# Last head group of the final token quarter: order of value projection, attention, scores and output projection on the PE, with the matching order of value evacuation and softmax on the Vector engine

A Trainium2 kernel in raw Bass, reviewed for correctness before it was run.

## The reference

~~~python
import numpy as np
import jax
import jax.numpy as jnp
def _softmax(x, axis=-1):
    return jax.nn.softmax(x, axis=axis)
def _gelu(x):
    return jax.nn.gelu(x, approximate=True)
def _silu(x):
    return jax.nn.silu(x)
def _sigmoid(x):
    return jax.nn.sigmoid(x)
def _layernorm(x, axis=-1, eps=1e-05):
    m = jnp.mean(x, axis=axis, keepdims=True)
    v = jnp.var(x, axis=axis, keepdims=True)
    return (x - m) / jnp.sqrt(v + eps)
def _scatter_add(tgt, idx, src, axis=0):
    return tgt.at[idx].add(src)
def _segment_sum(src, seg, n):
    return jax.ops.segment_sum(src, seg, n)
kernel_name = 'mk_adaln_ffn_d1_seqx_r8_5de5d0'
def setup_inputs(seed: int=0):
    np.random.seed(seed)
    _w = jnp.asarray
    def _rec_inputs():
        import jax
        import jax.numpy as jnp
        _rk = jax.random.key(seed)
        x = 7.22e-05 + 1 * jax.random.normal(jax.random.fold_in(_rk, 1), (32, 32, 256), jnp.float32)
        _lenS = 32 - jax.random.randint(jax.random.fold_in(_rk, 7), (32,), 0, max(1, 32 // 4) + 1, jnp.int32)
        _lenS2 = 32 - jax.random.randint(jax.random.fold_in(_rk, 8), (32,), 0, max(1, 32 // 4) + 1, jnp.int32)
        cond_2048 = 0.0061147 + 1.02565 * jax.random.normal(jax.random.fold_in(_rk, 11), (32, 256), jnp.float32)
        return (x, cond_2048)
    x, cond_2048 = _rec_inputs()
    def _L0_cond_setup():
        import jax, jax.numpy as jnp
        import numpy as np
        DIM = 256
        H = 16
        DH = 128
        INNER = H * DH
        MLP = 4 * DIM
        B, T = (2, 256)
        EPS = 1e-06
        def _ln(x):
            mu = jnp.mean(x, axis=-1, keepdims=True)
            var = jnp.var(x, axis=-1, keepdims=True)
            return (x - mu) * jax.lax.rsqrt(var + EPS)
        key = jax.random.key(seed)
        ks = jax.random.split(key, 12)
        s = 0.02
        return {'x': jax.random.normal(ks[0], (B, T, DIM), jnp.float32), 'timestep_embed': jax.random.normal(ks[1], (B, DIM), jnp.float32), 'ada_w': jax.random.normal(ks[2], (DIM, 6 * DIM), jnp.float32) * s, 'ada_b': jnp.zeros((6 * DIM,), jnp.float32), 'qkv_w': jax.random.normal(ks[3], (DIM, 3 * INNER), jnp.float32) * s, 'qkv_b': jnp.zeros((3 * INNER,), jnp.float32), 'out_w': jax.random.normal(ks[4], (INNER, DIM), jnp.float32) * s, 'out_b': jnp.zeros((DIM,), jnp.float32), 'ffn_w1': jax.random.normal(ks[5], (DIM, MLP), jnp.float32) * s, 'ffn_b1': jnp.zeros((MLP,), jnp.float32), 'ffn_w2': jax.random.normal(ks[6], (MLP, DIM), jnp.float32) * s, 'ffn_b2': jnp.zeros((DIM,), jnp.float32)}
    _L0_cond_all = _L0_cond_setup()
    _L0_cond_in = {k: v for k, v in _L0_cond_all.items() if k in ('ada_w', 'ada_b', 'qkv_w', 'qkv_b', 'out_w', 'out_b', 'ffn_w1', 'ffn_b1', 'ffn_w2', 'ffn_b2')}
    del _L0_cond_all
    def _L0_ffn_setup():
        import jax, jax.numpy as jnp
        import numpy as np
        EPS = 1e-08
        def _rmsnorm(x, g):
            return g * (x * jax.lax.rsqrt(jnp.mean(x * x, axis=-1, keepdims=True) + EPS))
        def _act_quant(x):
            scale = 127.0 / jnp.clip(jnp.max(jnp.abs(x), axis=-1, keepdims=True), 0.0001, None)
            y = jnp.clip(jnp.round(x * scale), -128, 127) / scale
            return x + jax.lax.stop_gradient(y - x)
        def _ternary_quant(w):
            s = jnp.mean(jnp.abs(w))
            wq = jnp.round(jnp.tanh(w / (s + EPS))) * jnp.arctanh(s)
            return w + jax.lax.stop_gradient(wq - w)
        def _linear_bit(x, w, g):
            xq = _act_quant(_rmsnorm(x, g))
            wq = _ternary_quant(w)
            return jnp.einsum('bsd,od->bso', xq, wq)
        key = jax.random.key(seed)
        k = jax.random.split(key, 4)
        B, S, D, H = (4, 256, 256, 1024)
        std_up = float(np.sqrt(2.0 / (D + H)))
        std_dn = float(np.sqrt(2.0 / (H + D)))
        return {'x': jax.random.normal(k[0], (B, S, D), dtype=jnp.float32), 'w1': jax.random.normal(k[1], (H, D), dtype=jnp.float32) * std_up, 'g1': jnp.ones((D,), dtype=jnp.float32), 'w2': jax.random.normal(k[2], (H, D), dtype=jnp.float32) * std_up, 'g2': jnp.ones((D,), dtype=jnp.float32), 'w3': jax.random.normal(k[3], (D, H), dtype=jnp.float32) * std_dn, 'g3': jnp.ones((H,), dtype=jnp.float32)}
    _L0_ffn_all = _L0_ffn_setup()
    _L0_ffn_in = {k: v for k, v in _L0_ffn_all.items() if k in ('w1', 'g1', 'w2', 'g2', 'w3', 'g3')}
    del _L0_ffn_all
    return {'x': x, 'cond_2048': cond_2048, 'L0_cond_ada_w': _L0_cond_in['ada_w'], 'L0_cond_ada_b': _L0_cond_in['ada_b'], 'L0_cond_qkv_w': _L0_cond_in['qkv_w'], 'L0_cond_qkv_b': _L0_cond_in['qkv_b'], 'L0_cond_out_w': _L0_cond_in['out_w'], 'L0_cond_out_b': _L0_cond_in['out_b'], 'L0_cond_ffn_w1': _L0_cond_in['ffn_w1'], 'L0_cond_ffn_b1': _L0_cond_in['ffn_b1'], 'L0_cond_ffn_w2': _L0_cond_in['ffn_w2'], 'L0_cond_ffn_b2': _L0_cond_in['ffn_b2'], 'L0_ffn_w1': _L0_ffn_in['w1'], 'L0_ffn_g1': _L0_ffn_in['g1'], 'L0_ffn_w2': _L0_ffn_in['w2'], 'L0_ffn_g2': _L0_ffn_in['g2'], 'L0_ffn_w3': _L0_ffn_in['w3'], 'L0_ffn_g3': _L0_ffn_in['g3']}
def reference(x, cond_2048, L0_cond_ada_w, L0_cond_ada_b, L0_cond_qkv_w, L0_cond_qkv_b, L0_cond_out_w, L0_cond_out_b, L0_cond_ffn_w1, L0_cond_ffn_b1, L0_cond_ffn_w2, L0_cond_ffn_b2, L0_ffn_w1, L0_ffn_g1, L0_ffn_w2, L0_ffn_g2, L0_ffn_w3, L0_ffn_g3):
    import jax
    import jax.numpy as jnp
    def _L0_cond_ref(x, timestep_embed, ada_w, ada_b, qkv_w, qkv_b, out_w, out_b, ffn_w1, ffn_b1, ffn_w2, ffn_b2):
        import jax, jax.numpy as jnp
        import numpy as np
        DIM = 256
        H = 16
        DH = 128
        INNER = H * DH
        MLP = 4 * DIM
        B, T = (2, 256)
        EPS = 1e-06
        def _ln(x):
            mu = jnp.mean(x, axis=-1, keepdims=True)
            var = jnp.var(x, axis=-1, keepdims=True)
            return (x - mu) * jax.lax.rsqrt(var + EPS)
        Bc, Tc, D = x.shape
        ada = (timestep_embed @ ada_w + ada_b)[:, None, :]
        shift1, scale1, gate1, shift2, scale2, gate2 = jnp.split(ada, 6, axis=-1)
        x1 = _ln(x) * (1.0 + scale1) + shift1
        qkv = (x1 @ qkv_w + qkv_b).reshape(Bc, Tc, 3, H, DH)
        q, k, v = (qkv[:, :, 0], qkv[:, :, 1], qkv[:, :, 2])
        scale = DH ** (-0.5)
        attn = jnp.einsum('bthd,bshd->bhts', q, k) * scale
        attn = jax.nn.softmax(attn, axis=-1)
        attn_out = jnp.einsum('bhts,bshd->bthd', attn, v).reshape(Bc, Tc, INNER)
        attn_out = attn_out @ out_w + out_b
        x = x + gate1 * attn_out
        x2 = _ln(x) * (1.0 + scale2) + shift2
        h = jax.nn.gelu(x2 @ ffn_w1 + ffn_b1, approximate=False)
        x = x + gate2 * (h @ ffn_w2 + ffn_b2)
        return x
    def _L0_ffn_ref(x, w1, g1, w2, g2, w3, g3):
        import jax, jax.numpy as jnp
        import numpy as np
        EPS = 1e-08
        def _rmsnorm(x, g):
            return g * (x * jax.lax.rsqrt(jnp.mean(x * x, axis=-1, keepdims=True) + EPS))
        def _act_quant(x):
            scale = 127.0 / jnp.clip(jnp.max(jnp.abs(x), axis=-1, keepdims=True), 0.0001, None)
            y = jnp.clip(jnp.round(x * scale), -128, 127) / scale
            return x + jax.lax.stop_gradient(y - x)
        def _ternary_quant(w):
            s = jnp.mean(jnp.abs(w))
            wq = jnp.round(jnp.tanh(w / (s + EPS))) * jnp.arctanh(s)
            return w + jax.lax.stop_gradient(wq - w)
        def _linear_bit(x, w, g):
            xq = _act_quant(_rmsnorm(x, g))
            wq = _ternary_quant(w)
            return jnp.einsum('bsd,od->bso', xq, wq)
        swish = jax.nn.silu(_linear_bit(x, w1, g1))
        x_v = _linear_bit(x, w2, g2)
        h = swish * x_v
        return _linear_bit(h, w3, g3)
    x = x + _L0_ffn_ref(_L0_cond_ref(x, cond_2048, L0_cond_ada_w, L0_cond_ada_b, L0_cond_qkv_w, L0_cond_qkv_b, L0_cond_out_w, L0_cond_out_b, L0_cond_ffn_w1, L0_cond_ffn_b1, L0_cond_ffn_w2, L0_cond_ffn_b2), L0_ffn_w1, L0_ffn_g1, L0_ffn_w2, L0_ffn_g2, L0_ffn_w3, L0_ffn_g3)
    return x
_drawn_inputs = setup_inputs
def setup_inputs(seed=0):
    import zlib
    import numpy as np
    out = dict(_drawn_inputs(seed))
    spreads = {'L0_cond_ada_b': (0.0, 0.1),
     'L0_cond_qkv_b': (0.0, 0.1),
     'L0_cond_out_b': (0.0, 0.1),
     'L0_cond_ffn_b1': (0.0, 0.31),
     'L0_cond_ffn_b2': (0.0, 0.1),
     'L0_ffn_g1': (1.0, 0.2),
     'L0_ffn_g2': (1.0, 0.2),
     'L0_ffn_g3': (1.0, 0.2)}
    factors = {}
    for name, (base, spread) in spreads.items():
        noise = np.random.default_rng([zlib.crc32(name.encode()), seed]).standard_normal(out[name].shape)
        drawn = base * np.exp(spread * noise) if base else spread * noise
        out[name] = jnp.asarray(drawn.astype(out[name].dtype))
    for name, factor in factors.items():
        out[name] = (out[name] * factor).astype(out[name].dtype)
    return out
~~~

## The kernel before

This version passed the check below.

Parts that the change does not touch are left out, as marked.

~~~python
from contextlib import ExitStack
import concourse.bass as bass
from concourse import mybir
F32 = mybir.dt.float32
F32R = mybir.dt.float32r
BF16 = mybir.dt.bfloat16
ALU = mybir.AluOpType
ACT = mybir.ActivationFunctionType
AX = mybir.AxisListType
P = 128
LN_EPS = 1e-6
RMS_EPS = 1e-8
QUANT_FLOOR = 1e-4
ROUND = 1.5 * 2.0 ** 23
ATANH_HALF = 0.5493061443340549
TERN_ORDER = (2, 0, 1)
FFN_STEPS = 34
class Count:
    def __init__(self, sem, start=0):
        self.sem, self.start, self.n = sem, start, 0
    def up(self, instruction):
        instruction.then_inc(self.sem, 1)
        self.n += 1
        return self.start + self.n
def adaln_bitffn(nc, x, cond, ada_w, ada_b, qkv_w, qkv_b, out_w, out_b, ffn_w1, ffn_b1, ffn_w2, ffn_b2,
                 w1, g1, w2, g2, w3, g3, out):
    NB, TB, D = x.shape
    T = NB * TB
    NT = T // P
    KD = D // P
    INNER = out_w.shape[0]
    DH = P
    H = INNER // DH
    HG = 4
    NG = H // HG
    GC = HG * DH
    MLP = ffn_w1.shape[1]
    MT = MLP // P
    BPT = P // TB
    SM_SCALE = float(DH) ** -0.5
    QT = 2 * P
    NQ = T // QT
    QB = QT // TB
    NPROJ = HG + 2
    HALVES = 2
    HW = GC // HALVES
    MC = MLP // 2
# ... lines 48 to 56 left out
    gate_rows_d = nc.dram_tensor("gate_rows_scratch", (NB, 2 * D), F32, kind="Internal").ap()
# ... lines 58 to 60 left out
    with ExitStack() as ctx:
        def sb(name, shape, dt=F32):
            return ctx.enter_context(nc.sbuf_tensor(name, shape, dt))
        def sem(name):
            return ctx.enter_context(nc.semaphore(name))
# ... lines 66 to 69 left out
        NBIAS = 6 * KD + 3 * H + MT
# ... lines 71 to 78 left out
        CH = 2 * KD * HW
        VW = KD * GC
        SLOT = HALVES * CH
# ... lines 82 to 141 left out
        TW = MLP * KD
# ... lines 143 to 178 left out
        bank = [ctx.enter_context(nc.psum_tensor(f"bank{i}", [P, 512], F32)) for i in range(8)]
# ... lines 180 to 265 left out
        out_mm = sem("out_mm")
        out_read = sem("out_read")
        gate1_read = sem("gate1_read")
        var2_ready = sem("var2_ready")
# ... lines 270 to 312 left out
        def _(sp):
# ... lines 314 to 395 left out
            with sp.Fori(0, NQ - 2) as g:
                Q = g + 1
# ... lines 398 to 406 left out
            Q = NQ - 1
# ... lines 408 to 421 left out
        def _(pe):
            def three_pass(dst, pairs, start=True, stop=True, late=None):
                hi = [(a, c) for a, b, c, d in pairs]
                left_lo = [(b, c) for a, b, c, d in pairs]
                right_lo = [(a, d) for a, b, c, d in pairs]
                seq = hi + (left_lo + right_lo if late is not None and late[0] == "rhs" else right_lo + left_lo)
                for i, (l, r) in enumerate(seq):
                    if late is not None and i == 2 * len(pairs):
# ... lines 430 to 432 left out
            def qk_unit(u, h, first=False, x1_late=None):
# ... lines 434 to 437 left out
                if h >= 2:
                    pe.wait_ge(qk_kept, 2 * HG * u + 2 * (h - 1))
                elif not first:
                    pe.wait_ge(v_kept, 2 * u - 1 + h)
                for s in range(2):
                    cols = [slice(c * CH + (s * KD + k) * HW + r * P, c * CH + (s * KD + k) * HW + (r + 1) * P)
                            for k in range(KD)]
                    mm = three_pass(proj_bank[h % 2][:, s * QT:(s + 1) * QT],
                                    [(w_hi[:, cols[k]], w_lo[:, cols[k]], x1_hi[:, k, :], x1_lo[:, k, :])
                                     for k in range(KD)], late=x1_late if s == 0 else None)
                mm.then_inc(projected, 1)
            def first_qk_unit(u, Q, first=False):
                pe.wait_ge(x1_hi_made, Q + 1)
                qk_unit(u, 0, first, ("rhs", x1_lo_made, Q + 1))
            def v_unit(u, t):
                if t == 0:
                    pe.wait_ge(vw_hi, u + 1)
# ... lines 455 to 458 left out
                three_pass(proj_bank[t][:, :],
                           [(x1_hi[:, k, tok], x1_lo[:, k, tok], w_hi[:, cols[k]], w_lo[:, cols[k]])
                            for k in range(KD)]).then_inc(projected, 1)
            def score(u, t, first=False):
                pe.wait_ge(qk_kept, 2 * HG * (u + 1))
                if not first:
# ... lines 465 to 469 left out
                mm.then_inc(scored, 1)
            def attend(u, t):
                pe.wait_ge(v_kept, 2 * u + t + 1)
                pe.wait_ge(probs_turned, BPT * (2 * u + t + 1))
# ... lines 474 to 476 left out
                mm.then_inc(attended, 1)
            def out_proj(u, t, hg):
                if t == 0:
                    pe.wait_ge(wo_hi_made, u + 1)
# ... lines 481 to 519 left out
            def tern_total(p):
                i = TERN_ORDER[p]
                pe.wait_ge(abs_ready, p + 1)
                if p == 0:
                    pe.wait_ge(gate_rows_made, 1)
                else:
                    pe.wait_ge(abs_read, p)
                pe.matmul(side[:, i:i + 1], ones[:, :], abs_sum[:, i:i + 1], start=True, stop=True).then_inc(abs_total, 1)
            def tern_turn(p):
                pe.wait_ge(tern_ready, p + 1)
                if p == 0:
                    pe.wait_ge(x1_ready, 2)
                else:
                    pe.wait_ge(tern_kept, 2 * p)
                for b in range(2):
                    dst = (wide_bank[0], turn_bank)[b][:, :].bitcast(BF16)
                    for m in range(MT):
                        c0 = b * MLP + m * P if TERN_ORDER[p] == 2 else m * D + b * P
                        src = tern[p % 2][:, c0:c0 + P]
                        mm = pe.transpose(dst[:, m * P:(m + 1) * P], src, ident_bf[:, :])
# ... lines 540 to 542 left out
            for hg in range(NG):
                for h in range(1 if hg == 0 else 0, HG):
                    qk_unit(hg, h, first=(hg == 0))
                if hg == 0:
                    x_turn(1, 1, wide_bank[0])
                v_unit(hg, 0)
                if hg == 3:
                    tern_turn(1)
                if hg >= 1:
                    for t in range(2):
                        attend(hg - 1, t)
                v_unit(hg, 1)
                if hg == 1:
                    tern_total(0)
                elif hg == 2:
                    tern_total(2)
                    tern_turn(0)
                elif hg == 3:
                    tern_turn(2)
                if hg == 0:
                    ada_cols(side, 3 * D, [ada2_in, ada2_in])
                else:
                    for t in range(2):
                        out_proj(hg - 1, t, hg - 1)
                for t in range(2):
                    score(hg, t, first=(hg == 0))
                if hg == 0:
                    gates()
                elif hg == 1:
                    tern_total(1)
            def x2_turn(b, dst=turn_bank):
# ... lines 574 to 578 left out
                mm.then_inc(x2_turned, 1)
            def ffn1(b, banks=wide_bank):
                pe.wait_ge(f1_lo_made, KD)
                pe.wait_ge(x2_hi_made, b + 1)
                for m in range(MT):
# ... lines 584 to 587 left out
                    mm = three_pass(banks[pair % 2][:, (m % 2) * QT:(m % 2 + 1) * QT],
                                    [(f1_hi[:, k, cols], f1_lo[:, k, cols], x2_hi[:, k, :], x2_lo[:, k, :])
                                     for k in range(KD)],
                                    late=("rhs", x2_lo_made, b + 1) if m == 0 else None)
                    if m % 2 == 1:
                        mm.then_inc(ffn1_mm, 1)
            def ffn2(b, t):
                pe.wait_ge(h_hi_made, (MT // 2) * (b + 1))
                pe.wait_ge(f2_lo_made, 2)
                pe.wait_ge(x2_scaled, b + 1)
                tok = slice(t * P, (t + 1) * P)
                three_pass(ffn2_bank[t][:, 0:D],
                           [(h_hi[:, m, tok], h_lo[:, m, tok], f2_hi[:, m, :], f2_lo[:, m, :])
                            for m in range(MT)],
                           late=("lhsT", h_lo_made, (MT // 2) * (b + 1)) if t == 0 else None).then_inc(ffn2_mm, 1)
            def end_ffn2(b):
                last = MT // 2 - 1
                for j in range(MT // 2):
                    pe.wait_ge(h_hi_made, (MT // 2) * b + j + 1)
                    for t in range(2):
# ... lines 608 to 610 left out
                        mm = three_pass(end_ffn2_bank[t][:, 0:D],
                                        [(h_hi[:, m, tok], h_lo[:, m, tok], f2_hi[:, m, :], f2_lo[:, m, :])
                                         for m in (2 * j, 2 * j + 1)], start=(j == 0), stop=(j == last),
                                        late=("lhsT", h_lo_made, (MT // 2) * b + j + 1) if t == 0 else None)
                        if j == last:
                            mm.then_inc(ffn2_mm, 1)
# ... lines 617 to 629 left out
                    pe.wait_ge(q_kept, 2 * b + t + 1)
                if read is not None:
                    pe.wait_ge(h_ready, 4 * b + read)
                for i in range(2):
                    for k in range(KD):
                        mm = pe.matmul(banks[i][:, :], qt_bf[:, t, i * KD + k, :], w12t[:, i, k, c * MC:(c + 1) * MC],
                                       start=(k == 0), stop=(k == KD - 1))
                mm.then_inc(z_mm, 1)
            def hq_turn(b, t, dst=turn_bank, rows=hq_bf):
                pe.wait_ge(hq_ready, 2 * b + t + 1)
                if t == 0:
                    pe.wait_ge(q_kept, 2 * b + 2)
                else:
                    pe.wait_ge(hq_kept, 2 * b + 1)
                for m in range(MT):
                    mm = pe.transpose(dst[:, :].bitcast(BF16)[:, m * P:(m + 1) * P], rows[:, m * P:(m + 1) * P],
                                      ident_bf[:, :])
                mm.then_inc(hq_turned, 1)
            def last_product(b, t, dst, rows=hqt_bf):
                pe.wait_ge(hq_kept, 2 * b + t + 1)
                for m in range(MT):
                    mm = pe.matmul(dst[:, 0:D], rows[:, m, :], w3t[:, m, :], start=(m == 0), stop=(m == MT - 1))
                mm.then_inc(last_mm, 1)
            with pe.Fori(0, NQ - 2) as g:
                u = NG * (g + 1)
                first_qk_unit(u, g + 1)
                for h in range(1, HG):
                    qk_unit(u, h)
                v_unit(u, 0)
                for t in range(2):
                    attend(u - 1, t)
                v_unit(u, 1)
                for t in range(2):
                    out_proj(u - 1, t, NG - 1)
                x_turn(g + 2, 0, wide_bank[0])
                for t in range(2):
                    score(u, t)
                for h in range(HG - 1):
                    qk_unit(u + 1, h)
                x2_turn(g)
                qk_unit(u + 1, HG - 1)
                v_unit(u + 1, 0)
                for t in range(2):
                    attend(u, t)
                v_unit(u + 1, 1)
                pe.wait_ge(x1_scaled, g + 3)
                ffn1(g)
                pe.wait_ge(out_read, 2 * (g + 1))
                for t in range(2):
                    out_proj(u, t, 0)
                for t in range(2):
                    score(u + 1, t)
                for t in range(2):
                    ffn2(g, t)
                for h in range(HG):
                    qk_unit(u + 2, h)
                v_unit(u + 2, 0)
                for t in range(2):
                    attend(u + 1, t)
                q_turn(g, 0)
                v_unit(u + 2, 1)
                pe.wait_ge(ffn2_read, 2 * g + 2)
                z_product(g, 0, 0)
                out_proj(u + 1, 0, 1)
                q_turn(g, 1)
                z_product(g, 0, 1, read=1)
                out_proj(u + 1, 1, 1)
                z_product(g, 1, 0, read=2)
                for t in range(2):
                    score(u + 2, t)
                z_product(g, 1, 1, read=3)
                for h in range(HG):
                    qk_unit(u + 3, h)
                for t in range(2):
                    v_unit(u + 3, t)
                hq_turn(g, 0)
                for t in range(2):
                    attend(u + 2, t)
                pe.wait_ge(h_ready, 4 * g + 4)
                last_product(g, 0, wide_bank[0])
                for t in range(2):
                    out_proj(u + 2, t, 2)
                score(u + 3, 0)
                hq_turn(g, 1)
                score(u + 3, 1)
                last_product(g, 1, wide_bank[1])
            a, b = NQ - 2, NQ - 1
            for hg in range(NG):
                u = NG * b + hg
                if hg == 0:
                    first_qk_unit(u, b)
                for h in range(1 if hg == 0 else 0, HG):
                    qk_unit(u, h)
                    if hg == 1 and h == HG - 2:
                        x2_turn(a)
                v_unit(u, 0)
                for t in range(2):
                    attend(u - 1, t)
                v_unit(u, 1)
                if hg == 1:
                    ffn1(a)
                    pe.wait_ge(out_read, 2 * b)
                elif hg == 2:
                    for t in range(2):
                        ffn2(a, t)
                for t in range(2):
                    out_proj(u - 1, t, (hg - 1) % NG)
                for t in range(2):
                    score(u, t)
            q_turn(a, 0)
            pe.wait_ge(ffn2_read, 2 * b)
            for c in range(2):
                z_product(a, 0, c, late_z_banks[c])
            q_turn(a, 1)
            for t in range(2):
                attend(u, t)
            for t in range(2):
                out_proj(u, t, NG - 1)
            for c in range(2):
                z_product(a, 1, c, late_z_banks[c], read=c + 1)
            x2_turn(b, end_x2_bank)
            ffn1(b, end_ffn1_bank)
            end_ffn2(b)
            for t in range(2):
                hq_turn(a, t, rows=late_hq)
                last_product(a, t, late_last_bank[t], late_hqt)
                if t == 0:
                    q_turn(b, 0, end_q_bank)
                    z_product(b, 0, 0, end_z_banks[0])
                    pe.wait_ge(ffn2_read, 2 * b + 2)
                    z_product(b, 0, 1, end_z_banks[1])
                    q_turn(b, 1, end_q_bank)
                    for c in range(2):
                        z_product(b, 1, c, end_z_banks[c], read=c + 1)
            pe.wait_ge(hq_kept, 2 * b)
            hq_turn(b, 0)
            pe.wait_ge(out_ready, 2 * b - 1)
            last_product(b, 0, late_last_bank[0])
            pe.wait_ge(hq_kept, 2 * b + 1)
            for i in range(2):
                if i == 0:
                    pe.wait_ge(hq_ready, 2 * b + 2)
                else:
                    pe.wait_ge(last_half_ready, 1)
                for m in range(MT // 2):
                    c0 = (i * MT // 2 + m) * P
                    mm = pe.transpose(end_half_bank[i][:, 0:D].bitcast(BF16)[:, m * P:(m + 1) * P], hq_bf[:, c0:c0 + P],
                                      ident_bf[:, :])
                mm.then_inc(hq_turned, 1)
            pe.wait_ge(out_ready, 2 * b)
            for m in range(MT):
                if m == 0:
                    pe.wait_ge(hq_kept, 2 * b + 2)
                elif m == MT // 2:
                    pe.wait_ge(last_half_kept, 1)
                mm = pe.matmul(late_last_bank[1][:, 0:D], late_hqt[:, m, :], w3t[:, m, :], start=(m == 0),
                               stop=(m == MT - 1))
            mm.then_inc(last_mm, 1)
        @block.vector
        def _(dve):
            own = Count(startup_steps)
            def after(n):
                dve.wait_ge(startup_steps, n)
            dve.wait_ge(ident_made, 2)
            dve.tensor_copy(ident_bf[:, :], ident[:, :]).then_inc(ident_bf_made, 1)
            def x_stats(i):
                dve.wait_ge(x_in[i], 16)
                for t in (2 * i, 2 * i + 1):
                    n = own.up(dve.bn_stats(bn[:, t, :], xin[:, t, :]))
                for t in (2 * i, 2 * i + 1):
                    after(n)
                    n = own.up(dve.bn_aggr(mv[:, t, :], bn[:, t, :]))
                after(n)
                dve.tensor_scalar(var_eps[:, 2 * i:2 * i + 2], mv[:, 2 * i:2 * i + 2, 1], LN_EPS, None,
                                  ALU.add).then_inc(var_ready, 1)
            def x_norm(Q, slot, col):
                dve.wait_ge(rstd_ready, Q + 1)
                for t in range(2):
                    dve.tensor_scalar(xn[:, 2 * slot + t, :].unsqueeze(1), xin[:, bass.ds(2 * Q + t, 1), :],
                                      mv[:, col + t, 0:1], rstd[:, col + t:col + t + 1], ALU.subtract,
                                      ALU.mult).then_inc(xn_ready, 1)
            def x1_condition(Q, j):
                return ada_t[:, j:j + KD, bass.ds(Q * QB, QB)].unsqueeze(3).broadcast_to([P, KD, QB, TB])
            def x1_place(place):
                return x1[:, :, place * QT:(place + 1) * QT].rearrange("p k (b t) -> p k b t", b=QB)
            def x1_scale(Q, src, place):
                dve.wait_ge(x_turned, Q + 1)
                s4 = src[:, :].rearrange("p (k b t) -> p k b t", k=KD, b=QB)
                dve.tensor_tensor(x1_place(place), s4, x1_condition(Q, KD), ALU.mult).then_inc(x1_scaled, 1)
            def x1_shift(Q, place):
                dve.wait_ge(x1_scaled, Q + 1)
                dve.tensor_tensor(x1_place(place), x1_place(place), x1_condition(Q, 0), ALU.add).then_inc(x1_ready, 1)
            def x1_split(Q, place):
                src = x1[:, :, place * QT:(place + 1) * QT]
                dve.tensor_copy(x1_hi[:, :, :], src).then_inc(x1_hi_made, 1)
                dve.wait_ge(x1_hi_made, Q + 1)
                dve.tensor_tensor(x1_lo[:, :, :], src, x1_hi[:, :, :].bitcast(F32), ALU.subtract).then_inc(x1_lo_made, 1)
            def ada_columns(i, src):
                dve.wait_ge(ada_mm, i + 1)
                dst = ada_t[:, 2 * KD * i:2 * KD * (i + 1), :]
                first = 3 * KD * i
                n = own.up(dve.tensor_tensor(
                    dst, src[:, 0:2 * KD * NB].rearrange("p (j b) -> p j b", j=2 * KD),
                    bias_cols[:, first:first + 2 * KD].unsqueeze(2).broadcast_to([P, 2 * KD, NB]), ALU.add))
# ... lines 834 to 841 left out
            def split_v(u, first=False):
# ... lines 843 to 845 left out
                dve.tensor_copy(w_hi[:, SLOT:], w_stage[:, SLOT:]).then_inc(vw_hi, 1)
            def split_wo(u):
                dve.wait_ge(wo_in, 16 * (u + 1))
                dve.wait_ge(out_mm, 2 * u)
# ... lines 850 to 867 left out
            def tern_make(p):
# ... lines 869 to 873 left out
                dve.scalar_tensor_tensor(dst, tern_stage[i], thr[:, i, 0:1], dst, ALU.is_gt,
                                         ALU.subtract).then_inc(tern_ready, 1)
            def keep_v(u, hg, t, first=False):
                dve.wait_ge(projected, NPROJ * u + HG + t + 1)
                if not first:
# ... lines 879 to 935 left out
            for t in range(2):
                keep_v(0, 0, t, first=True)
            split_v(1)
            ada_columns(1, wide_bank[1])
# ... lines 940 to 947 left out
            for t in range(2):
                keep_v(1, 1, t)
            split_v(2)
            tern_thresholds(0)
# ... lines 952 to 959 left out
            for t in range(2):
                keep_v(2, 2, t)
            split_v(3)
            tern_thresholds(2)
# ... lines 964 to 970 left out
            for t in range(2):
                keep_v(3, 3, t)
            dve.wait_ge(x1_ready, 2)
            x1_split(1, 1)
# ... lines 975 to 982 left out
            def residual(b, steps):
                dve.wait_ge(gate1_in, 16 * BPT * (b + 1))
                dve.wait_ge(out_mm, 2 * NG * (b + 1))
                for t in range(2):
                    dve.tensor_tensor(xa[:, t, :], out_bank[:, t * D:(t + 1) * D], out_b_row[:, :], ALU.add).then_inc(
                        out_read, 1)
                for t in range(2):
                    dve.wait_ge(out_read, 2 * b + t + 1)
                    dve.tensor_tensor(xa[:, t, :], xa[:, t, :], gate1[:, t, :], ALU.mult).then_inc(gate1_read, 1)
                for t in range(2):
# ... lines 993 to 1012 left out
            def end_residual(b, steps, xa, product):
                dve.wait_ge(out_mm, 2 * NG * (b + 1))
                for t in range(2):
                    dve.tensor_tensor(product[:, t, :], out_bank[:, t * D:(t + 1) * D], gate1[:, t, :],
                                      ALU.mult).then_inc(out_read, 1)
                dve.wait_ge(end_base_made, 2)
                for t in range(2):
                    dve.wait_ge(out_read, 2 * b + t + 1)
                    n = steps.up(dve.tensor_tensor(xa[:, t, :], xa[:, t, :], product[:, t, :], ALU.add))
                for t in range(2):
# ... lines 1023 to 1093 left out
            def hidden_max(b, t, steps, h_sb=h_sb, weighted=None, end=False):
# ... lines 1095 to 1101 left out
                if weighted is None:
                    dve.wait_ge(g3_in, 16)
                    n = steps.up(dve.tensor_tensor(h, h, g3_row[:, :], ALU.mult))
                    ffn_after(n)
                else:
                    dve.wait_ge(h_weighted, weighted)
                n = steps.up(dve.tensor_reduce(hamax[:, t:t + 1], h, AX.X, ALU.max, apply_absolute_value=True))
# ... lines 1109 to 1133 left out
            with dve.Fori(0, NQ - 2) as g:
# ... lines 1135 to 1138 left out
                split_v(u)
                split_wo(u - 1)
                for t in range(2):
                    softmax_norm(u - 1, t)
# ... lines 1143 to 1149 left out
                for t in range(2):
                    keep_v(u, 0, t)
                split_v(u + 1)
                residual(g, steps)
# ... lines 1154 to 1165 left out
                for t in range(2):
                    at_low(u, t)
                keep_v(u + 1, 1, 0)
                for j in range(MT // 2):
                    h_high(g, j)
                keep_v(u + 1, 1, 1)
                split_v(u + 2)
                split_wo(u + 1)
                for t in range(2):
                    softmax_shift(u + 1, t)
                for t in range(2):
                    ffn_residual(g, t)
                    softmax_norm(u + 1, t)
                maxima = [quantise_max(g, t, steps) for t in range(2)]
                for t in range(2):
                    quantise_round(g, t, steps, maxima[t])
                for t in range(2):
                    at_low(u + 1, t)
                for c in range(HALVES):
                    split_qk(u + 3, c)
                keep_v(u + 2, 2, 0)
                hidden(g, 0, 0)
                keep_v(u + 2, 2, 1)
                hidden(g, 0, 1)
                split_wo(u + 2)
                hidden(g, 1, 0)
                softmax_shift(u + 2, 0)
                split_v(u + 3)
                softmax_shift(u + 2, 1)
                hidden(g, 1, 1)
                hidden_round(g, 0, steps, hidden_max(g, 0, steps))
                for t in range(2):
                    softmax_norm(u + 2, t)
                maximum = hidden_max(g, 1, steps)
                for t in range(2):
                    at_low(u + 2, t)
                hidden_round(g, 1, steps, maximum)
                split_qk(u + 4, 0)
                split_qk(u + 4, 1)
                for t in range(2):
                    keep_v(u + 3, 3, t)
                dve.wait_ge(projected, NPROJ * (u + NG))
                dve.wait_ge(x1_ready, g + 3)
                x1_split(g + 2, 0)
                for t in range(2):
                    output(g, t, wide_bank[t])
            assert steps.n == FFN_STEPS, steps.n
            a, b = NQ - 2, NQ - 1
            u = NG * b
            steps = Count(ffn_steps, FFN_STEPS * a)
            for t in range(2):
                softmax_shift(u - 1, t)
            split_v(u)
            split_wo(u - 1)
            for t in range(2):
                softmax_norm(u - 1, t)
            for c in range(HALVES):
                split_qk(u + 1, c)
            for t in range(2):
                at_low(u - 1, t)
            for t in range(2):
                keep_v(u, 0, t)
            split_v(u + 1)
            residual(a, steps)
            for t in range(2):
                softmax_shift(u, t)
            for t in range(2):
                x2_norm(a, t)
            split_wo(u)
            for t in range(2):
                softmax_norm(u, t)
            x2_scale(a)
            x2_low(a)
            for c in range(HALVES):
                split_qk(u + 2, c)
            for t in range(2):
                at_low(u, t)
            keep_v(u + 1, 1, 0)
            for j in range(MT // 2):
                h_high(a, j)
            keep_v(u + 1, 1, 1)
            split_v(u + 2)
            split_wo(u + 1)
            for t in range(2):
                softmax_shift(u + 1, t)
            for t in range(2):
                softmax_norm(u + 1, t)
            for c in range(HALVES):
                split_qk(u + 3, c)
            for t in range(2):
                at_low(u + 1, t)
            for t in range(2):
                keep_v(u + 2, 2, t)
            split_v(u + 3)
            split_wo(u + 2)
            for t in range(2):
                ffn_residual(a, t)
            for t in range(2):
                softmax_shift(u + 2, t)
            for t in range(2):
                softmax_norm(u + 2, t)
            maxima = [quantise_max(a, t, steps) for t in range(2)]
            for t in range(2):
                at_low(u + 2, t)
            for t in range(2):
                quantise_round(a, t, steps, maxima[t])
            for t in range(2):
                keep_v(u + 3, 3, t)
            u = u + 3
            for t in range(2):
                softmax_shift(u, t)
            split_wo(u)
            for t in range(2):
                softmax_norm(u, t)
            hidden(a, 0, 0, late_z_banks[0], late_h)
            for t in range(2):
                at_low(u, t)
            hidden(a, 0, 1, late_z_banks[1], late_h)
            end_residual(b, steps, late_xa, xn2)
            for t in range(2):
                x2_norm(b, t, late_xa)
            x2_scale(b, end_x2_bank)
            x2_low(b)
            for j in range(MT // 2):
                m = slice(2 * j, 2 * j + 2)
                if j < 2:
                    hidden(a, 1, j, late_z_banks[j], late_h)
                h_high(b, j)
                dve.wait_ge(h_hi_made, (MT // 2) * b + j + 1)
                dve.tensor_tensor(h_lo[:, m, :], hf[:, m, :], h_hi[:, m, :].bitcast(F32), ALU.subtract).then_inc(h_lo_made, 1)
            hidden_round(a, 0, steps, hidden_max(a, 0, steps, late_h, 1), late_h)
            end_ffn_residual(b, 0, late_xa)
            maxima = [quantise_max(b, 0, steps, late_xa), None]
            end_ffn_residual(b, 1, late_xa)
            quantise_round(b, 0, steps, maxima[0])
            maxima[1] = quantise_max(b, 1, steps, late_xa)
            quantise_round(b, 1, steps, maxima[1])
            output(a, 0, late_last_bank[0])
            maximum = hidden_max(a, 1, steps, late_h, 2)
            hidden(b, 0, 0, end_z_banks[0])
            hidden_round(a, 1, steps, maximum, late_h)
            hidden(b, 0, 1, end_z_banks[1])
            maximum = hidden_max(b, 0, steps, late_weighted, 4, True)
            hidden(b, 1, 0, end_z_banks[0])
            hidden_round(b, 0, steps, maximum, late_weighted)
            hidden(b, 1, 1, end_z_banks[1])
            half = slice(MC, MLP)
            row, rounded = late_weighted[:, 1, :], h_sb[:, 1, half]
            dve.wait_ge(h_ready, 4 * NQ)
            n = steps.up(dve.tensor_tensor(row[:, half], h_sb[:, 1, half], g3_row[:, half], ALU.mult))
            ffn_after(n)
            maximum = hidden_max(b, 1, steps, late_weighted, 5, True)
            output(a, 1, late_last_bank[1])
            n = hidden_scales(b, 1, steps, maximum)
            ffn_after(n)
            dve.tensor_scalar(row[:, 0:MC], row[:, 0:MC], hqscale[:, 1:2], ROUND, ALU.mult, ALU.add).then_inc(hq_rounded, 1)
            dve.wait_ge(hsq_ready, 2 * NQ)
            n = steps.up(dve.tensor_scalar(rounded, row[:, half], hqscale[:, 1:2], ROUND, ALU.mult, ALU.add))
            ffn_after(n)
            dve.wait_ge(hq_turned, 2 * b + 1)
            dve.tensor_scalar(hq_bf[:, half], rounded, -ROUND, None, ALU.add).then_inc(last_half_ready, 1)
            output(b, 0, late_last_bank[0])
            dve.wait_ge(hq_turned, 2 * b + 3)
            dve.wait_ge(last_mm, 2 * b)
            dve.tensor_copy(late_hqt[:, MT // 2:, :], end_half_bank[1][:, 0:D].bitcast(BF16).rearrange(
                "p (m t) -> p m t", m=MT // 2)).then_inc(last_half_kept, 1)
            output(b, 1, late_last_bank[1])
        @block.scalar
        def _(act):
            act.dma_start(xin[:, 0:2, :], x_d[:, 0:2, :]).then_inc(x_in[0], 16)
            act.dma_start(bias_rows[0:QKVB, :], ada_b.rearrange("(r c) -> r c", c=P)).then_inc(bias_in, 16)
            act.dma_start(bias_rows[QKVB:B1, :], qkv_b.rearrange("(r c) -> r c", c=P)).then_inc(bias_in, 16)
            act.dma_start(bias_rows[B1:NBIAS, :], ffn_b1.rearrange("(r c) -> r c", c=P)).then_inc(bias_in, 16)
            def keep_qk(u, hg, h):
                act.wait_ge(projected, NPROJ * u + h + 1)
                for s, dst in enumerate((q_t, k_t)):
                    c = QKVB + s * H + hg * HG + h
                    act.activation(dst[:, h, :], proj_bank[h % 2][:, s * QT:(s + 1) * QT], ACT.Identity,
                                   bias=bias_cols[:, c:c + 1]).then_inc(qk_kept, 1)
            def gather(u, t):
                act.wait_ge(scored, 2 * u + t + 1)
                src = att_bank[t][:, :].rearrange("p (h c) -> p h c", h=HG)
                for j in range(BPT):
                    r = slice(j * TB, (j + 1) * TB)
                    act.copy(scores[r, t, :, :], src[r, :, r]).then_inc(gathered, 1)
            def exponent(u, t):
                act.wait_ge(shifted, 2 * u + t + 1)
                act.activation(scores[:, t, :, :], scores[:, t, :, :], ACT.Exp, scale=SM_SCALE).then_inc(exp_done, 1)
            def at_high(u, t):
                act.wait_ge(attended, 2 * u + t + 1)
                act.copy(at_hi[:, t, :, :], att_bank[t][:, :].rearrange("p (h c) -> p h c", h=HG)).then_inc(at_hi_made, 1)
            def keep_and_exponent(u, hg):
                keep_qk(u, hg, 0)
                exponent(u - 1, 0)
                keep_qk(u, hg, 1)
                exponent(u - 1, 1)
                keep_qk(u, hg, 2)
                keep_qk(u, hg, 3)
            def load_table(function):
                act.activation(table_dump[:, :], ident[:, 0:1], function).then_inc(table_loaded, 1)
            def high_wo(u, first=False):
                act.wait_ge(wo_in, 16 * (u + 1))
                if not first:
                    act.wait_ge(out_mm, 2 * u)
                act.copy(wo_hi[:, :, :], wo_stage[:, :, :]).then_inc(wo_hi_made, 1)
            def tern_abs(p):
                i = TERN_ORDER[p]
                act.wait_ge(tern_in[i], 16)
                if p >= 1:
                    act.wait_ge(abs_ready, p)
# ... lines 1376 to 1385 left out
            def tern_keep(p):
                i = TERN_ORDER[p]
                for b in range(2):
                    act.wait_ge(tern_turned, 2 * p + b + 1)
                    src = (wide_bank[0], turn_bank)[b][:, :].bitcast(BF16)
                    if i < 2:
                        ins = act.copy(w12t[:, i, b, :], src)
                    else:
                        ins = act.copy(w3t[:, :, b * P:(b + 1) * P], src.rearrange("p (m c) -> p m c", m=MT))
                    ins.then_inc(tern_kept, 1)
# ... lines 1396 to 1720 left out
_INS = ["x", "cond_2048", "L0_cond_ada_w", "L0_cond_ada_b", "L0_cond_qkv_w", "L0_cond_qkv_b", "L0_cond_out_w",
        "L0_cond_out_b", "L0_cond_ffn_w1", "L0_cond_ffn_b1", "L0_cond_ffn_w2", "L0_cond_ffn_b2", "L0_ffn_w1",
        "L0_ffn_g1", "L0_ffn_w2", "L0_ffn_g2", "L0_ffn_w3", "L0_ffn_g3"]
_OUT = ((32, 32, 256), "float32")
def kernel(**inputs):
# ... lines 1726 to 1730 left out
    for name in _INS:
        a = np.ascontiguousarray(inputs[name])
        arrays[f"in_{name}"] = a
        args.append(nc.dram_tensor(f"in_{name}", a.shape, mybir.dt.from_np(a.dtype), kind="ExternalInput").ap())
    shape, dtype = _OUT
    args.append(nc.dram_tensor("out_0", shape, mybir.dt.from_np(np.dtype(dtype)), kind="ExternalOutput").ap())
# ... lines 1737 to 1740 left out
~~~

## The change

The change shortens the critical path into the last attention step. In the final head group of the last quarter, the PE issues the scores as early as it can, right after the previous group's attention and the first value tile. The output projection and the second value tile then fill the time of the softmax. The Vector engine follows the same order: it keeps value tile 0, does the softmax, splits the output weights, and keeps value tile 1 just before the hidden product.

~~~diff
--- before.py
+++ after.py
@@ -721,22 +721,32 @@
                 for h in range(1 if hg == 0 else 0, HG):
                     qk_unit(u, h)
                     if hg == 1 and h == HG - 2:
                         x2_turn(a)
-                v_unit(u, 0)
-                for t in range(2):
-                    attend(u - 1, t)
-                v_unit(u, 1)
-                if hg == 1:
-                    ffn1(a)
-                    pe.wait_ge(out_read, 2 * b)
-                elif hg == 2:
+                if hg < NG - 1:
+                    v_unit(u, 0)
                     for t in range(2):
-                        ffn2(a, t)
-                for t in range(2):
-                    out_proj(u - 1, t, (hg - 1) % NG)
-                for t in range(2):
-                    score(u, t)
+                        attend(u - 1, t)
+                    v_unit(u, 1)
+                    if hg == 1:
+                        ffn1(a)
+                        pe.wait_ge(out_read, 2 * b)
+                    elif hg == 2:
+                        for t in range(2):
+                            ffn2(a, t)
+                    for t in range(2):
+                        out_proj(u - 1, t, (hg - 1) % NG)
+                    for t in range(2):
+                        score(u, t)
+                else:
+                    for t in range(2):
+                        attend(u - 1, t)
+                    v_unit(u, 0)
+                    for t in range(2):
+                        score(u, t)
+                    for t in range(2):
+                        out_proj(u - 1, t, hg - 1)
+                    v_unit(u, 1)
             q_turn(a, 0)
             pe.wait_ge(ffn2_read, 2 * b)
             for c in range(2):
                 z_product(a, 0, c, late_z_banks[c])
@@ -1268,16 +1278,16 @@
             for t in range(2):
                 at_low(u + 2, t)
             for t in range(2):
                 quantise_round(a, t, steps, maxima[t])
-            for t in range(2):
-                keep_v(u + 3, 3, t)
             u = u + 3
+            keep_v(u, 3, 0)
             for t in range(2):
                 softmax_shift(u, t)
+            for t in range(2):
+                softmax_norm(u, t)
             split_wo(u)
-            for t in range(2):
-                softmax_norm(u, t)
+            keep_v(u, 3, 1)
             hidden(a, 0, 0, late_z_banks[0], late_h)
             for t in range(2):
                 at_low(u, t)
             hidden(a, 0, 1, late_z_banks[1], late_h)
~~~

## The check

The check is the build for the chip, then a run in the instruction-level simulator with its race detector on. The run must end, and the outputs must be finite and agree with the reference within bounds. The ways it can end:

A. it passes
B. a data race: two accesses to the same memory (SBUF, PSUM or DRAM) that nothing orders, a PSUM bank conflict among them
C. a semaphore race: a wait that different increments can meet, or an increment or clear that is not ordered with a wait and can change what the wait sees
D. deadlock or hang: instructions wait on each other for ever, whether the build finds the cycle, the simulator stops, or the run times out
E. NaN or inf turns up in an output or on the way
F. wrong values: finite, but they differ from the reference by more than the check allows
G. a read of memory that was never written or still holds another tile's data, or an access out of bounds
H. the build refuses the kernel: no space, an operand or instruction that the hardware rules do not allow, or a check of the builder such as low-precision accumulation
I. the chip stops the program with an error

## The review, before the run

The sizes are NQ=4, NG=4, a=2 and b=3. The changed group is u=15.

**Counts and deadlock.**
- `keep_v(15,3,0)` waits for projected 95 and `keep_v(15,3,1)` for 96. The PE still issues four qk units, then v 0, then v 1, so each count keeps its meaning.
- `attend(15,t)` needs v_kept 31 and 32, and the Vector engine still produces them in that order.
- `split_wo(15)` waits for out_mm 30. `out_proj(14,*)` supplies it and needs nothing that the Vector engine does later.
- `softmax_norm` needs `exponent`, which needs `shifted`, which needs `gather`, which needs `score(15,t)`. The score follows `attend(14,*)` and `at_low(14)`, and both are earlier in their engines' programs. No cycle is visible.

**SBUF and attention banks.**
- `scores`: `gather` waits only on `scored`. `score(15)` still follows `attend(14)` on the PE, and that waits for `probs_turned`. Safe.
- Value buffer: `attend(14,*)` now precedes both v units, so `projected` alone orders `keep_v` after those reads. Safe.
- `at_hi`/`at_lo`: `out_proj(14)` still precedes `attend(15)`. Safe.
- Output weights: `split_wo` keeps its out_mm wait, so moving it behind `softmax_norm` is harmless.
- Arithmetic, shapes and dtypes are unchanged.

**Projection banks: least trust.** `v_unit(15,1)` writes `proj_bank[1]` and `keep_v(15,3,1)` reads it. The PE then runs `q_turn(a, 0)`, `pe.wait_ge(ffn2_read, 2 * b)` and `z_product(a, 0, c, late_z_banks[c])` for both c. The definition of `late_z_banks` is not shown, but the banks can be counted.

There are eight banks: two proj, two att, two wide, one turn and one out. Early `side` appears to be `wide_bank[1]`, since `ada_columns(1, wide_bank[1])` reads what `ada_cols(side, ...)` wrote. The two z products take four banks with no read wait between them. The turn bank is rewritten by `q_turn(a, 1)`, the att banks by `attend(u, t)`, and the out bank holds a live accumulation. Only wide and proj remain, so the z products overwrite `proj_bank[0]` and `proj_bank[1]`.

The visible waits before that write are these:
- ffn2_read 6 comes from `ffn_residual(a,t)`, ahead of `keep_v` in the Vector program.
- q_kept 5 in `z_product` has no matching copy in the visible Vector program, so the Scalar engine must make it.
- `read` is None for tile 0, so no h_ready wait applies.
- No visible PE wait on v_kept stands before the z products. The next one is in `attend(15,0)`, after them.

In the old order, both `keep_v` calls preceded `softmax_shift(15,*)`. If the Scalar engine runs `exponent(15,*)` before keeping q, then q_kept 5 implied shifted, and shifted implied that both value tiles had been evacuated. That indirect chain is the likely reason the old version was clean.

The new Vector order is `keep_v 0`, shift, norm, `split_wo`, `keep_v 1`. The chain now covers only tile 0. After `keep_v(15,3,1)` the next Vector work is `hidden(a,0,0)`, which itself needs z; v_kept is the direct signal that could close the gap.

The gap is real in time. After `exponent`, the Vector engine still has two norms and the weight split to do. Meanwhile the PE needs only the q copy and up to four 512-column matmuls before it writes `proj_bank[1]`. The Trainium skill's page "PSUM — Partial Sum Buffer" says that a TensorE write and a VectorE access to one bank and quadrant are not arbitrated and must be guarded by semaphore.

A hidden v_kept wait in `q_turn` or on the Scalar engine would save the version. The 13 omitted lines before `z_product`'s q_kept wait look filled by `q_turn` itself and the head of `z_product`.

**Second suspicion.** `scored` 32 and out_mm 30 no longer imply that `v_unit(15,1)` has finished reading x1 and the weights. A hidden wait that used either as a proxy before reusing those buffers would also become a race.

Chances: A 0.24, B 0.65, C 0.01, D 0.03, E 0.01, F 0.04, G 0.01, H 0.005, I 0.005.

Forecast: B

## The result

The version failed with a data race.

~~~text
PsumBankConflict: PSUM bank conflict (core 0): DVE READ(bank1) and the earlier PE WRITE(bank1) both use PSUM bank 1, partitions 0-31, and nothing orders them: the earlier instruction is PE instruction #2082 and engine DVE is only synchronized with PE instructions through #2070. Two engines may not access one 2048-byte PSUM bank within the same 32-partition quadrant at the same time, reads included and whether or not their bytes overlap (here partitions 0-127 on PE and 0-127 on DVE): the bank is one single-ported RAM per partition and the hardware does not arbitrate. On trn2 the NEFF runs to completion and NRT reports TRAINIUM_NC_ERROR_TYPE_PSUM_COLLISION (NRT_EXEC_COMPLETED_WITH_ERR, code 1004), a colliding read can return corrupted data and a colliding Activation or DVE write is mostly dropped; measured for every pairing of a PE write, an Activation read or write and a DVE read or write in one block, clean across quadrants and across banks. Order the two with a semaphore wait, or put them on different banks. (neuron-cc's scheduler fences such pairs, in a pass concourse does not run; Tile serializes the accesses to each PSUM bank.)
Prior Instruction I-2433 :  PE Matmult out=[dt.float32@bank1_set:[[512, 128], [1, 512]]] in=[dt.bfloat16@w12t_set+3584:[[4096, 128], [1, 512]], dt.bfloat16@bf_work_set+1408:[[2048, 128], [1, 128]]] start_tensor_calc=False stop_tensor_calc=True tile_size=(128, 128) tile_position=(0, 0)  update:S[z_mm]++1
Current Instruction I-3948 : DVE TensorTensor wait:S[attended]>=30 out=[dt.float32@v_sb_set+512:[[1024, 128], [1, 512]]] in=[dt.float32@bank1_set:[[512, 128], [1, 512]], dt.float32@bv_row_set+1536:[[2048, 128], [1, 512]]] op=AluOpType.add  update:S[v_kept]++1
~~~

## The repair

A later version passed the same check. Against the failing version:

~~~diff
--- before.py
+++ after.py
@@ -743,18 +743,20 @@
                     v_unit(u, 0)
                     for t in range(2):
                         score(u, t)
                     for t in range(2):
                         out_proj(u - 1, t, hg - 1)
                     v_unit(u, 1)
             q_turn(a, 0)
             pe.wait_ge(ffn2_read, 2 * b)
             for c in range(2):
+                if c == 1:
+                    pe.wait_ge(v_kept, 2 * (u + 1))
                 z_product(a, 0, c, late_z_banks[c])
             q_turn(a, 1)
             for t in range(2):
                 attend(u, t)
             for t in range(2):
                 out_proj(u, t, NG - 1)
             for c in range(2):
                 z_product(a, 1, c, late_z_banks[c], read=c + 1)
             x2_turn(b, end_x2_bank)
@@ -1268,31 +1270,32 @@
                 keep_v(u + 2, 2, t)
             split_v(u + 3)
             split_wo(u + 2)
             for t in range(2):
                 ffn_residual(a, t)
             for t in range(2):
                 softmax_shift(u + 2, t)
             for t in range(2):
                 softmax_norm(u + 2, t)
-            maxima = [quantise_max(a, t, steps) for t in range(2)]
+            maxima = [quantise_max(a, 0, steps), None]
             for t in range(2):
                 at_low(u + 2, t)
-            for t in range(2):
-                quantise_round(a, t, steps, maxima[t])
+            maxima[1] = quantise_max(a, 1, steps)
+            quantise_round(a, 0, steps, maxima[0])
             u = u + 3
             keep_v(u, 3, 0)
             for t in range(2):
                 softmax_shift(u, t)
-            for t in range(2):
-                softmax_norm(u, t)
+            quantise_round(a, 1, steps, maxima[1])
+            softmax_norm(u, 0)
+            keep_v(u, 3, 1)
+            softmax_norm(u, 1)
             split_wo(u)
-            keep_v(u, 3, 1)
             hidden(a, 0, 0, late_z_banks[0], late_h)
             for t in range(2):
                 at_low(u, t)
             hidden(a, 0, 1, late_z_banks[1], late_h)
             end_residual(b, steps, late_xa, xn2)
             for t in range(2):
                 x2_norm(b, t, late_xa)
             x2_scale(b, end_x2_bank)
             x2_low(b)
~~~

## Which parts matter

Each of these was run through the same check:

- only the part of the repair at lines 752 to 752 (from `z_product(a, 0, c, late_z_banks[c])`) of the failing version: passed the check
- only the part of the repair at lines 1277 to 1281 (from `maxima = [quantise_max(a, t, steps) for t in range(2)]`) of the failing version: deadlocked ("DeadlockException: Deadlock detected! / simulate(): machine quiescent with 47 timeline(s) still parked — deadlock: /   core 0 I-2426: parked on DeviceAcquire { device: Engine { engine: PE, component: WAIT_STAGE }, role: OTHER, parts: DeviceParts { mask: 65535, mode: 0 } }")
- only the part of the repair at lines 1286 to 1289 (from `for t in range(2):`) of the failing version: failed with a data race ("RaceCondition: Single-core race (core 0) / WRITE(work) without proper synchronization with prior op READ(work) which is Activation instruction #408, but this WRITE is only synchronized with Activation instructions through #406. / Prior Instruction I-4747 : ACT Activation wait:S[q_rounded]>=12 out=[dt.bfloat16@bf_work_set+512:[[2048, 128], [1, 512]]] in=[dt.float32@work_set+3584:[[5120, 128], [1, 512]], -12582912, 1, 0] func=ActivationFunctionType.Copy  update:S[q_ready]++1")

## Why

**The two instructions.** The failing read adds from `bv_row_set+1536`. That is 3 × 512, so it belongs to head group 3. It writes `v_sb_set+512`, which is value tile 1, and waits for `attended` 30 = 2 × 15, so u = 15. It is `keep_v(u, 3, 1)` in its new place, and it reads `proj_bank[1]`, which is therefore bank 1.

The earlier write reads `w12t_set+3584`. With KD = 2, MLP = 1024 and MC = 512, that offset is 2048 + 1024 + 512, so i = 1, k = 1, c = 1. It closes `z_product(a, 0, c, late_z_banks[c])` for c = 1. It cannot be the product of tile 1, because that stands after `attend(u, t)`, which waits for v_kept 32.

**Order on the PE.** After `v_unit(u, 1)` the PE issues `q_turn(a, 0)`, the wait on `ffn2_read`, and the two z products. The Vector read waits for projected 96, which the last matmul of `v_unit(u, 1)` raises.

The message says the Vector engine is ordered with the PE only through #2070 and that the write is #2082. Four transposes plus two times four matmuls make exactly these 12 steps. The body of `q_turn` is not printed; four transposes is inferred from the four blocks of `qt_bf` per tile.

**The fault.** The old code placed both `keep_v` calls of the group before `softmax_shift(u, t)`. The change moved tile 1 behind the shift, both norms and `split_wo(u)`. No printed PE wait asks for v_kept 32 before the z product of c = 1, and the message says that nothing orders the two accesses.

The report calls the PE write the earlier one. In that run the z product therefore reached bank 1 before the read of the value tile.

**The repair.** `pe.wait_ge(v_kept, 2 * (u + 1))` before c = 1 asks for 32, and only `keep_v(u, 3, 1)` completes that count. Applied alone, it passed. It is a true cure, because the write to bank 1 now follows the completion of the read.

It closes no cycle. On the Vector engine, `keep_v(u, 3, 1)` stands before `hidden(a, 0, 0, ...)`. What it needs, projected 96 and attended 30, is issued earlier on the PE. The product of c = 0 needed no added wait, as the lone run shows.

**The rest of the repair.** The Vector reordering is not needed for the cure. Its two parts belong together, since they move `quantise_round(a, 1, ...)` from one place to the other.

- The part at 1277–1281 alone deletes that call, so nothing issues the rounding of tile 1. The simulation then deadlocks, with a PE instruction among the parked ones. The call stood in the Vector program before both `keep_v` calls and the softmax of group 15. The Scalar lines that consume its result are left out, so the exact path to I-2426 is not shown.
- The part at 1286–1289 alone issues the call twice. The reported race is a write to `work` against the activation that waits for q_rounded 12 and fills `bf_work_set+512`. That fits the second rounding of tile 1. The run stopped there, so it does not show whether this order alone would order bank 1.

Together they bring `keep_v(u, 3, 1)` ahead of one norm and `split_wo(u)`, so the new PE wait should be shorter. No timing is shown.

**Not settled.** What ordered bank 1 before the change is not visible. A chain through `shifted`, `exponent` and `q_kept` fits, but most of the Scalar program, its issue order included, is left out.

## On a chip

It could also do harm on a chip: the z product can overwrite value tile 1 before it is kept, and `attend(u, 1)` would then use wrong values; this rests on the code's order and the tool message. If the two accesses overlap in time, the Trainium skill's page "PSUM — Partial Sum Buffer" says the hardware does not arbitrate, raises a collision error (status 1004), and can return corrupted data to the reader.

## The review in hindsight

The forecast was right, and for the right reason. The deciding step was to ask what the PE writes after `v_unit(15,1)` and which wait covers the evacuation: "No visible PE wait on v_kept stands before the z products." Counting the eight banks put `proj_bank[1]` among the z banks although the definition of `late_z_banks` is not printed, and the run confirmed bank 1. The review also named the missing signal, v_kept, which is the one the repair waits on.

One estimate was too short. The review gave "up to four 512-column matmuls before it writes `proj_bank[1]`". The message places bank 1 at i = 1 of c = 1, so six matmuls come first: four for c = 0 and two for i = 0 of c = 1. The window is a little smaller, and the verdict does not depend on it. The claim that `proj_bank[0]` is overwritten as well was not confirmed. The explanation of the old version through the Scalar engine remains a guess.

## What to carry to other kernels

When an evacuation of a PSUM bank is moved later in its engine's program, list every later write to that physical bank, including those made under another name, and look for a wait on the evacuation's own semaphore before each. A kernel that was clean without such a wait may have been ordered only through other work that used to follow the evacuation. Apply a reordering whole: here half of a move lost a call and deadlocked, and the other half issued it twice and raced.
